# A change to a kernel

A Trainium2 kernel in raw Bass. Each change is traced through the code before it is run; then its result is given, and at the end why.

## The inputs

The reference program's inputs, by name, type and shape:

~~~text
x: float32 [12500, 256]
src: int32 [212500]
dst: int32 [212500]
L0_gnn_W_gcn: float32 [256, 64]
L0_gnn_b_gcn: float32 [64]
L0_gnn_g0: float32 [64]
L0_gnn_beta0: float32 [64]
L0_gnn_W1: float32 [64, 256]
L0_gnn_a_src1: float32 [4, 64]
L0_gnn_a_dst1: float32 [4, 64]
L0_gnn_b1: float32 [256]
L0_gnn_g1: float32 [256]
L0_gnn_beta1: float32 [256]
L0_gnn_W2: float32 [256, 256]
L0_gnn_a_src2: float32 [4, 64]
L0_gnn_a_dst2: float32 [4, 64]
L0_gnn_b2: float32 [256]
L0_gnn_g2: float32 [256]
L0_gnn_beta2: float32 [256]
L0_ffn_gamma: float32 [256]
L0_ffn_beta: float32 [256]
L0_ffn_Wr: float32 [256, 8]
L0_ffn_br: float32 [8]
L0_ffn_W1: float32 [8, 256, 512]
L0_ffn_b1: float32 [8, 512]
L0_ffn_W2: float32 [8, 512, 256]
L0_ffn_b2: float32 [8, 256]
~~~

## The kernel

This version passes the check below. Parts that the changes do not touch are left out, as marked.

~~~python
from contextlib import ExitStack
import concourse.bass as bass
from concourse import mybir
P = 128
F32 = mybir.dt.float32
BF16 = mybir.dt.bfloat16
I32 = mybir.dt.int32
U32 = mybir.dt.uint32
ALU = mybir.AluOpType
ACT = mybir.ActivationFunctionType
AX = mybir.AxisListType.X
MAX = bass.bass_isa.ReduceOp.max
HEADS, HID = 4, 64
FEAT = HEADS * HID
ROW = FEAT + HEADS
WIDE = FEAT + 2 * HEADS
CH = 4
GE = CH * P
RING = 4
# ... lines 20 to 48 left out
class Mem:
# ... lines 50 to 52 left out
    def sb(self, name, shape, dt=F32):
        return self.ctx.enter_context(self.nc.sbuf_tensor(self.stage + name, shape, dt))
    def ps(self, name, shape=(P, 512), dt=F32):
        return self.ctx.enter_context(self.nc.psum_tensor(self.stage + name, list(shape), dt))
# ... lines 57 to 65 left out
class Shapes:
    def __init__(self, n, e, experts, hidden):
# ... lines 68 to 71 left out
        self.NG = -(-e // GE)
        self.LAST = e - (self.NG - 1) * GE
# ... lines 74 to 83 left out
def wait(eng, sem, count):
    if not isinstance(count, int) or count > 0:
        eng.wait_ge(sem, count)
# ... lines 87 to 99 left out
def build_constants(nc, M, K, S):
# ... lines 101 to 103 left out
    count_i = M.sb("count_i", [P, P], I32)
    count = M.sb("count", [P, P])
    part_i = M.sb("part_i", [P, 1], I32)
# ... lines 107 to 109 left out
    K.update(ident=ident, ones=ones, zeros=zeros, count=count, part=part, eps=eps, real=real)
    filled, counted = M.sem("const_filled"), M.sem("const_counted")
    with nc.Block() as block:
# ... lines 113 to 121 left out
        def _(dve):
# ... lines 123 to 126 left out
            dve.tensor_copy(count[:, :], count_i[:, :])
# ... lines 128 to 130 left out
def build_edge_tables(nc, M, K, S, src, dst, mod_rows):
    N, E, NG, NT, GT, LAST = S.N, S.E, S.NG, S.NT, S.GT, S.LAST
    src_t = M.sb("src_t", [P, NG, CH], I32)
    mod_t = M.sb("mod_t", [P, NG, CH])
    win_t = M.sb("win_t", [P, NG, CH])
    first_w = M.sb("first_w", [P, NG], I32)
    in_first = M.sb("in_first", [P, NG])
    in_next = M.sb("in_next", [P, NG])
    spread_ok = M.sb("spread_ok", [1, 1], I32)
    lw = M.sb("lead_w", [GT, NT])
    K.update(src_t=src_t, mod_t=mod_t, win_t=win_t, first_w=first_w, in_first=in_first, in_next=in_next,
# ... lines 142 to 146 left out
    with ExitStack() as scope:
        T = Mem(nc, scope)
        raw_d = T.sb("raw_d", [GT, NT, GE], I32)
        raw_s = T.sb("raw_s", [GT, NT, GE], I32)
        win_i = T.sb("win_i", [GT, NT, GE], I32)
        mod_i = T.sb("mod_i", [GT, NT, GE], I32)
        flat = K["feat"][0:GT, :, :].rearrange("p w f -> p (w f)")
        f_dst, f_src, f_win = [flat[:, n * NT * GE:(n + 1) * NT * GE].rearrange("p (t e) -> p t e", t=NT)
                               for n in range(3)]
        f_mod = T.sb("f_mod", [GT, NT, GE])
        b_mod = T.sb("b_mod", [GT, NT, GE], BF16)
        least = T.sb("least", [GT, NT])
        most = T.sb("most", [GT, NT])
        least_i = T.sb("least_i", [GT, NT], I32)
        lw_i = T.sb("lw_i", [GT, NT], I32)
        lm_i = T.sb("lm_i", [GT, NT], I32)
# ... lines 163 to 168 left out
        nowhere = T.sb("nowhere", [1, GE])
        turn = [T.ps(f"turn{i}") for i in range(2)]
        def rows(x, t, full):
            return x[t * GT * GE:(t * GT + full) * GE].rearrange("(g e) -> g e", e=GE)
        @nc_block(nc)
        def _(block):
            @block.sync
            def _(sp):
                for raw, x, got in ((raw_d, dst, loaded_d), (raw_s, src, loaded_s)):
                    if raw is raw_s:
                        sp.wait_ge(filled, 1)
                    for t in range(NT):
                        full = GT if t < NT - 1 else GT - 1
                        if full:
                            sp.dma_start(raw[0:full, t, :], rows(x, t, full)).then_inc(got, 16)
                    tail = x[(NG - 1) * GE:E].rearrange("(a e) -> a e", a=1)
                    sp.dma_start(raw[GT - 1:GT, NT - 1, 0:LAST], tail).then_inc(got, 16)
                if LAST < GE:
                    before = dst[(NG - 1) * GE - (GE - LAST):(NG - 1) * GE].rearrange("(a e) -> a e", a=1)
                    sp.dma_start(raw_d[GT - 1:GT, NT - 1, LAST:GE], before).then_inc(loaded_d, 16)
# ... lines 189 to 191 left out
                if LAST < GE:
                    sp.dma_start(f_mod[GT - 1:GT, NT - 1, LAST:GE], nowhere[0:1, LAST:GE]).then_inc(padded, 16)
# ... lines 194 to 200 left out
            def _(dve):
                link = Chain(dve, step)
                dve.memset(nowhere[:, :], NOWHERE)
                dve.wait_ge(loaded_d, 16 * (NT - (GT == 1) + 1 + (LAST < GE)))
# ... lines 205 to 219 left out
                dve.tensor_copy(lwb[:, :, :], lw[:, :].unsqueeze(2).to_broadcast([GT, NT, P]))
                dve.tensor_copy(lmb[:, :, :], lm[:, :].unsqueeze(2).to_broadcast([GT, NT, P]))
# ... lines 222 to 228 left out
                for t in range(NT):
                    g = slice(t * GT, (t + 1) * GT)
                    for f, out in ((f_src, src_t), (f_win, win_t), (f_mod, mod_t)):
                        dve.wait_ge(turned, n + 1)
                        v = turn[n % 2][:, 0:CH * GT].rearrange("p (c g) -> p g c", c=CH)
# ... lines 234 to 242 left out
            def _(pe):
                n = 0
                pe.wait_ge(rows_ready, 3)
                if LAST < GE:
                    pe.wait_ge(padded, 16)
                for t in range(NT):
                    for f in (f_src, f_win, f_mod):
                        if n >= 2:
                            pe.wait_ge(taken, n - 1)
                        for c in range(CH):
# ... lines 253 to 271 left out
def build_any_degrees(nc, M, K, S):
# ... lines 273 to 275 left out
    Q = 4 * CH
    with ExitStack() as scope:
        T = Mem(nc, scope)
        cb = T.sb("deg_count", [P, P], BF16)
        mb = T.sb("deg_mod", [P, NG * CH], BF16)
        wb = T.sb("deg_win", [P, NG * CH], BF16)
# ... lines 282 to 284 left out
        acc = T.ps("deg_ps")
        @nc_block(nc)
        def _(block):
            @block.vector
            def _(dve):
                def program(dve):
                    link = Chain(dve, step)
                    dve.memset(zb[:, :], 0.0).then_inc(built, 1)
                    dve.tensor_copy(cb[:, :], K["count"][:, :])
                    dve.tensor_copy(mb[:, :], K["mod_t"][:, :, :].rearrange("p g c -> p (g c)"))
                    link(dve.tensor_copy(wb[:, :], K["win_t"][:, :, :].rearrange("p g c -> p (g c)")))
                    def hots(i, b):
# ... lines 297 to 299 left out
                        dve.tensor_tensor(hot_m[:, b, :, :], cb[:, :].unsqueeze(1).to_broadcast([P, Q, P]),
                                          mb[:, at].unsqueeze(2).to_broadcast([P, Q, P]), ALU.is_equal)
                        dve.tensor_tensor(hot_w[:, b, :, :], cb[:, 0:NW].unsqueeze(1).to_broadcast([P, Q, NW]),
                                          wb[:, at].unsqueeze(2).to_broadcast([P, Q, NW]),
# ... lines 304 to 327 left out
def build_gcn_input(nc, M, K, S, x, W_gcn, mod_rows):
    N, NW, NWP, TAIL, WB, NB, NG = S.N, S.NW, S.NWP, S.TAIL, S.WB, S.NB, S.NG
    EIGHT = 8
# ... lines 331 to 340 left out
    with ExitStack() as scope:
        T = Mem(nc, scope)
        wg = T.sb("w_gcn", [P, 2, HID])
# ... lines 344 to 349 left out
        mods = T.sb("gi_mods", [P, RING, EIGHT, GE], BF16)
        equal = T.sb("gi_equal", [P, MINE, GE], BF16)
        away = T.sb("gi_away", [P, EIGHT - MINE, GE], BF16)
        same = T.sb("gi_same", [P, EIGHT - MINE, GE], BF16)
        less_p = T.sb("gi_less_p", [P, 1])
        ps_t = [T.ps(f"gi_pt{i}") for i in range(2)]
        ps_o = [T.ps(f"gi_po{i}") for i in range(2)]
        @nc_block(nc)
        def _(block):
            @block.sync
            def _(sp):
# ... lines 361 to 367 left out
                def spread(i, c):
# ... lines 369 to 371 left out
                    rows = mod_rows[bass.ds(o * EIGHT, EIGHT), :].rearrange("(a g) e -> a (g e)", a=1)
                    sp.dma_start(mods[:, c, :, :].rearrange("p g e -> p (g e)"),
                                 rows.to_broadcast([P, EIGHT * GE])).then_inc(mods_in[c], 16)
                pace(sp, NO, [(spread, 0)], RING)
            @block.vector
            def _(dve):
# ... lines 378 to 396 left out
                def takes(i, c):
                    for slot in range(2):
# ... lines 399 to 401 left out
                        dve.tensor_scalar(feat[:, bass.ds(w, 1), 0:HID].squeeze(1), ps_o[slot][:, 0:HID],
# ... lines 403 to 414 left out
                if S.LAST < GE:
# ... lines 416 to 445 left out
            def _(pe):
                pe.wait_ge(w_in, 16)
                linear(pe, K, S, 2, stage, ps_t, xt, ps_o, wg, HID, staged, turned, copied, product, placed)
def build_fast_degrees(nc, M, K, S):
    NG, NW, NT, GT = S.NG, S.NW, S.NT, S.GT
# ... lines 451 to 453 left out
    with ExitStack() as scope:
        T = Mem(nc, scope, "fd_")
# ... lines 456 to 458 left out
        rows = T.sb("rows", [GT, NT, 2, P])
        ps_t = [T.ps(f"pt{i}") for i in range(2)]
        acc = T.ps("acc")
        @nc_block(nc)
        def _(block):
            @block.vector
            def _(dve):
                def program(dve):
# ... lines 467 to 469 left out
                    dve.wait_ge(windows, 1)
                    for side, w in enumerate((K["lead_w"], next_w)):
                        dve.tensor_tensor(at[:, :, side, :],
                                          K["count"][0:GT, 0:NW].unsqueeze(1).to_broadcast([GT, NT, NW]),
                                          w[:, :].unsqueeze(2).to_broadcast([GT, NT, NW]), ALU.is_equal)
                    for t in range(NT):
                        dve.wait_ge(turned, t + 1)
                        dve.tensor_copy(rows[:, t, :, :], ps_t[t % 2][0:GT, 0:2 * P].rearrange(
                            "g (s p) -> g s p", s=2)).then_inc(taken, 1)
                    dve.wait_ge(done, 1)
                    dve.tensor_copy(K["deg"][:, :], acc[:, 0:NW])
                when(dve, ok, True, program)
            @block.tensor
            def _(pe):
                def program(pe):
                    pe.wait_ge(masked, 1)
                    for t in range(NT):
                        wait(pe, taken, t - 1)
                        for side in range(2):
                            mm = pe.transpose(ps_t[t % 2][0:GT, side * P:(side + 1) * P],
                                              share[:, side, t * GT:(t + 1) * GT], K["ident"][:, :])
                        mm.then_inc(turned, 1)
                    pe.wait_ge(taken, NT)
                    for t in range(NT):
                        for side in range(2):
                            mm = pe.matmul(acc[:, 0:NW], rows[:, t, side, :], at[:, t, side, :],
                                           start=(t + side == 0), stop=(t == NT - 1 and side == 1))
                    mm.then_inc(done, 1)
                when(pe, ok, True, program)
def build_gcn_table(nc, M, K, S, table):
    NW, WB, NB = S.NW, S.WB, S.NB
    feat = K["feat"]
    dinv = K["dinv"]
    step, rooted, placed, stored = [M.sem("gt_" + n) for n in "step rooted placed stored".split()]
    with nc.Block() as block:
        @block.vector
        def _(dve):
            link = Chain(dve, step)
            link(dve.tensor_scalar(K["deg"][:, :], K["deg"][:, :], 1.0, 1.0, ALU.add, ALU.max))
            dve.wait_ge(rooted, 1)
            link(dve.reciprocal(dinv[:, :], K["deg"][:, :]))
            for b in range(NB):
                v = feat[:, b * WB:(b + 1) * WB, 0:HID]
                dve.tensor_tensor(v, v, dinv[:, b * WB:(b + 1) * WB].unsqueeze(2).to_broadcast([P, WB, HID]),
                                  ALU.mult).then_inc(placed, 1)
        @block.scalar
        def _(act):
            act.wait_ge(step, 1)
            act.activation(K["deg"][:, :], K["deg"][:, :], ACT.Sqrt).then_inc(rooted, 1)
        @block.sync
        def _(sp):
            for b in range(NB):
                sp.wait_ge(placed, b + 1)
                rows = table[b * WB * P:(b + 1) * WB * P, :].rearrange("(w p) f -> p w f", p=P)
                sp.dma_start(rows, feat[:, b * WB:(b + 1) * WB, 0:HID]).then_inc(stored, 16)
            sp.wait_ge(stored, 16 * NB)
def linear(pe, K, S, parts, stage, ps_t, xt, ps_o, weights, width, staged, turned, copied, product, placed):
    def turn(i, c):
        w, slot = 2 * i + c, c % 2
        pe.wait_ge(staged, w + 1)
        wait(pe, copied, w - 1)
        for k in range(parts):
            mm = pe.transpose(ps_t[slot][:, k * P:k * P + P], stage[:, slot, k * P:k * P + P], K["ident"][:, :])
        mm.then_inc(turned, 1)
    def multiply(i, c):
        w, slot = 2 * i + c, c % 2
        pe.wait_ge(copied, w + 1)
        wait(pe, placed, w - 1)
        for k in range(parts):
            mm = pe.matmul(ps_o[slot][:, 0:width], xt[:, slot, k * P:k * P + P], weights[:, k, 0:width],
                           start=(k == 0), stop=(k == parts - 1))
# ... lines 541 to 550 stand in the diff
    return B
def fast_edges(L, M, K, S, B, table, mod_rows, width, gat):
    NG = S.NG
    feat = K["feat"]
    idx_staged, begun = M.sem(L + "idx_staged"), M.sem(L + "begun")
    rows_in = [M.sem(f"{L}rows_in{j}") for j in range(RING)]
    hot_built, summed, added = M.sem(L + "hot_built"), M.sem(L + "summed"), M.sem(L + "added")
    if gat:
        mod_in = [M.sem(f"{L}mod_in{j}") for j in range(RING)]
        tab_staged, near_made = M.sem(L + "tab_staged"), M.sem(L + "near_made")
        logit_step, weighed, msg_made = M.sem(L + "logit_step"), M.sem(L + "weighed"), M.sem(L + "msg_made")
    rows_used = msg_made if gat else summed
    def gather(pool):
        def group(i, c):
            g = RING * i + c
            pool.wait_ge(idx_staged, g + 1)
            wait(pool, rows_used, g - 3)
            pool.sem_inc(begun, 1)
            for k in range(CH):
                pool.indirect_dma_start(B["rows"][:, c, k, :], None, table,
                                        bass.IndirectOffsetOnAxis(ap=B["idx"][:, c, k:k + 1], axis=0)
                                        ).then_inc(rows_in[c], 16)
        pace(pool, NG, [(group, 0)], RING)
    def send_mods(sp):
        def group(i, c):
            g = RING * i + c
            wait(sp, hot_built, g - 3)
            sp.dma_start(B["mod"][:, c, :], mod_rows[one(g), :].to_broadcast([P, GE])).then_inc(mod_in[c], 16)
        pace(sp, NG, [(group, 0)], RING)
    def act_program(act):
        regs = [act.alloc_register(f"{L}act_w{j}") for j in range(RING)]
        def stage(i, c):
            j, g = c % RING, RING * i + c
            wait(act, rows_in[j], 64 * (i + c // RING))
            act.copy(B["idx"][:, j, :], at1(K["src_t"], g)).then_inc(idx_staged, 1)
            if not gat:
                return
            wait(act, near_made, g - 3)
            if j == 0:
                act.load(regs, K["first_w"][0:1, bass.ds(g, RING)])
            w = act.snap(regs[j], min_val=0, max_val=S.NW - 1)
            for side, mask in enumerate(("in_first", "in_next")):
                ins = act.activation(B["tab"][:, j, side, :], K["tab24"][:, bass.ds(w + side, 1), :].squeeze(1),
                                     ACT.Copy, scale=K[mask][:, one(g)])
            ins.then_inc(tab_staged, 1)
        def weigh(i, c):
# ... lines 597 to 602 stand in the diff
        def look(i, c):
            j, g, b = c % RING, RING * i + c, c % 2
            pe.wait_ge(hot_built, g + 1)
            pe.wait_ge(tab_staged, g + 1)
            wait(pe, logit_step, 4 * (g - 2) + 1)
            for k in range(CH):
                for side in range(2):
                    mm = pe.matmul(B["ps_near"][b][:, 24 * k:24 * k + 24], B["hot_t"][:, j, k * P:(k + 1) * P],
                                   B["tab"][:, j, side, :], start=(side == 0), stop=(side == 1))
            mm.then_inc(near_made, 1)
        def total(i, c):
            j, g, b = c % RING, RING * i + c, c % 2
            if gat:
                pe.wait_ge(msg_made, g + 1)
            else:
                pe.wait_ge(hot_built, g + 1)
                pe.wait_ge(rows_in[j], 64 * (i + c // RING + 1))
            wait(pe, added, g - 1)
            for k in range(CH):
                rhs = B["msg"][:, b, k, :] if gat else B["rows"][:, j, k, :]
                mm = pe.matmul(B["ps_sum"][b][:, 0:width], B["hot"][:, j, k, :], rhs, start=(k == 0),
                               stop=(k == CH - 1))
            mm.then_inc(summed, 1)
        pace(pe, NG, [(total, 1), (look, 3)] if gat else [(total, 0)], RING)
    def dve_program(dve):
        regs = [dve.alloc_register(f"{L}dve_w{j}") for j in range(RING)]
        def add(i, c):
            g, b = RING * i + c, c % 2
            if c % RING == 0:
                dve.load(regs, K["first_w"][0:1, bass.ds(g, RING)])
            w = dve.snap(regs[c % RING], min_val=0, max_val=S.NW - 1)
            dve.wait_ge(summed, g + 1)
            wait(dve, added, g)
            for side, mask in enumerate(("in_first", "in_next")):
                to = feat[:, bass.ds(w + side, 1), 0:width].squeeze(1)
                ins = dve.scalar_tensor_tensor(out=to, in0=B["ps_sum"][b][:, 0:width],
                                               scalar=K[mask][:, one(g)], in1=to, op0=ALU.mult,
                                               op1=ALU.add)
            ins.then_inc(added, 1)
        def hots(i, c):
            j, g = c % RING, RING * i + c
            wait(dve, summed, g - 3)
            if gat:
# ... lines 646 to 652 stand in the diff
            j, g, b = c % RING, RING * i + c, c % 2
            near, logit = B["near"][:, b, :, :], B["logit"][:, b, :, :]
            dve.wait_ge(near_made, g + 1)
            link = Chain(dve, logit_step, 4 * g)
            link(dve.tensor_reduce(near, B["ps_near"][b][:, 0:24 * CH].rearrange("p (c v s) -> p c v s", c=CH, s=3),
                                   AX, ALU.add))
            dve.wait_ge(rows_in[j], 64 * (i + c // RING + 1))
            link(dve.tensor_tensor(logit, B["rows"][:, j, :, FEAT:ROW], near[:, :, 0:HEADS], ALU.add))
            link(dve.scalar_tensor_tensor(out=logit, in0=logit, scalar=SLOPE, in1=logit, op0=ALU.mult, op1=ALU.max))
            dve.tensor_tensor(logit, logit, near[:, :, HEADS:2 * HEADS], ALU.subtract).then_inc(logit_step, 1)
        def messages(i, c):
            j, g, b = c % RING, RING * i + c, c % 2
# ... lines 665 to 671 stand in the diff
    return dict(gather=gather, send_mods=send_mods, act=act_program, pe=pe_program, dve=dve_program)
def general_buffers(T, gat):
    G = dict(rel=T.sb("rel", [P, CH]), win=T.sb("win_now", [P, 1]))
    if gat:
        G.update(relb=T.sb("relb", [P, CH, P]), hot_t=T.sb("hot_tf", [P, GE]), ps_rel=T.ps("ps_rel"),
                 ps_as=T.ps("ps_as"), asb=T.sb("asb", [P, CH, P]), top=T.sb("top", [P, 1]),
                 masked=T.sb("masked", [P, GE]))
    return G
def any_edges(L, M, K, S, B, G, table, width, gat, maxima=False):
    NG, NW = S.NG, S.NW
    feat = K["feat"]
    names = ("step", "rows_in", "spread", "looked", "weighed", "summed", "window", "begun")
    step, rows_in, spread, looked, weighed, summed, window, begun = [M.sem(L + "any_" + n) for n in names]
    STEPS = 5 + 4 * HEADS if maxima else 11 if gat else 4
    rel, win = G["rel"], G["win"]
    def pairs(eng, body):
        with eng.Fori(0, NW) as w:
            with eng.Fori(0, NG) as g:
                body(w, g, w * NG + g)
    def gather(pool):
        def pair(w, g, n):
            pool.wait_ge(step, STEPS * n + 2)
            pool.sem_inc(begun, 1)
            for k in range(CH):
                pool.indirect_dma_start(B["rows"][:, 0, k, :], None, table,
                                        bass.IndirectOffsetOnAxis(ap=B["idx"][:, 0, k:k + 1], axis=0)
                                        ).then_inc(rows_in, 16)
        pairs(pool, pair)
    def act_program(act):
        def pair(w, g, n):
            act.wait_ge(step, STEPS * n + 9)
            act.activation(B["msg"][:, 0, :, FEAT:ROW], B["logit"][:, 0, :, :], ACT.Exp).then_inc(weighed, 1)
        if gat and not maxima:
            pairs(act, pair)
    def pe_program(pe):
        def row_of(ps, cols):
            for k in range(CH):
                mm = pe.matmul(ps[:, k * P:(k + 1) * P], cols[:, k, :], K["ident"][:, :], start=True, stop=True)
            return mm
        def pair(w, g, n):
            if gat:
                pe.wait_ge(step, STEPS * n + 3)
                row_of(G["ps_rel"], G["relb"]).then_inc(spread, 1)
            if maxima:
                for h in range(HEADS):
                    pe.wait_ge(step, STEPS * n + (6 + 4 * h))
                    row_of(G["ps_as"], G["asb"]).then_inc(looked, 1)
                return
            if gat:
                pe.wait_ge(step, STEPS * n + 5)
                for k in range(CH):
                    mm = pe.matmul(B["ps_near"][0][:, 8 * k:8 * k + 8], G["hot_t"][:, k * P:(k + 1) * P],
                                   at1(K["near_tab"], w), start=True, stop=True)
                mm.then_inc(looked, 1)
            pe.wait_ge(step, STEPS * n + (STEPS - 1))
            pe.wait_ge(rows_in, 64 * n + 64)
            for k in range(CH):
                rhs = B["msg"][:, 0, k, :] if gat else B["rows"][:, 0, k, :]
                mm = pe.matmul(B["ps_sum"][0][:, 0:width], B["hot"][:, 0, k, :], rhs, start=(k == 0),
                               stop=(k == CH - 1))
            mm.then_inc(summed, 1)
        pairs(pe, pair)
    def dve_program(dve):
        count = K["count"][:, :].unsqueeze(1).to_broadcast([P, CH, P])
        relc = rel[:, :].unsqueeze(2).to_broadcast([P, CH, P])
        def largest(link, w, n):
            link(dve.tensor_scalar(G["hot_t"][:, :], G["ps_rel"][:, :], K["part"][:, 0:1], None, ALU.is_equal))
            link(dve.tensor_scalar(G["hot_t"][:, :], G["hot_t"][:, :], 1.0, 1.0e30, ALU.subtract, ALU.mult))
            dve.wait_ge(rows_in, 64 * n + 64)
            for h in range(HEADS):
                a_s = B["rows"][:, 0, :, FEAT + h:FEAT + h + 1].to_broadcast([P, CH, P])
                link(dve.tensor_copy(G["asb"][:, :, :], a_s))
                dve.wait_ge(looked, HEADS * n + (h + 1))
                link(dve.tensor_tensor(G["masked"][:, :], G["ps_as"][:, :], G["hot_t"][:, :], ALU.add))
                link(dve.tensor_reduce(G["top"][:, :], G["masked"][:, :], AX, ALU.max))
                to = K["shift_src"][:, one(w), h:h + 1].squeeze(1)
                link(dve.tensor_tensor(to, to, G["top"][:, :], ALU.max))
        def sums(link, w, n):
            link(dve.tensor_tensor(B["hot"][:, 0, :, :], count, relc, ALU.is_equal))
            if gat:
                near = B["ps_near"][0][:, 0:8 * CH].rearrange("p (c v) -> p c v", c=CH)
                logit = B["logit"][:, 0, :, :]
                dve.wait_ge(spread, n + 1)
                link(dve.tensor_scalar(G["hot_t"][:, :], G["ps_rel"][:, :], K["part"][:, 0:1], None,
                                       ALU.is_equal))
                dve.wait_ge(looked, n + 1)
                dve.wait_ge(rows_in, 64 * n + 64)
                link(dve.tensor_tensor(logit, B["rows"][:, 0, :, FEAT:ROW], near[:, :, 0:HEADS], ALU.add))
                link(dve.scalar_tensor_tensor(out=logit, in0=logit, scalar=SLOPE, in1=logit, op0=ALU.mult,
                                              op1=ALU.max))
                link(dve.tensor_tensor(logit, logit, near[:, :, HEADS:2 * HEADS], ALU.subtract))
                link(dve.tensor_scalar(logit, logit, 0.0, None, ALU.min))
                dve.wait_ge(weighed, n + 1)
                out = B["msg"][:, 0, :, 0:FEAT].rearrange("p c (h f) -> p c h f", h=HEADS)
                rows = B["rows"][:, 0, :, 0:FEAT].rearrange("p c (h f) -> p c h f", h=HEADS)
                link(dve.tensor_tensor(out, rows, B["msg"][:, 0, :, FEAT:ROW].unsqueeze(3).to_broadcast(
                    [P, CH, HEADS, HID]), ALU.mult))
            dve.wait_ge(summed, n + 1)
            to = feat[:, one(w), 0:width].squeeze(1)
            link(dve.tensor_tensor(to, to, B["ps_sum"][0][:, 0:width], ALU.add))
        dve.memset(win[:, :], -1.0).then_inc(window, 1)
        with dve.Fori(0, NW) as w:
            dve.wait_ge(window, w + 1)
            dve.tensor_scalar(win[:, :], win[:, :], 1.0, None, ALU.add).then_inc(window, 1)
            with dve.Fori(0, NG) as g:
                n = w * NG + g
                link = Chain(dve, step, STEPS * n)
                dve.wait_ge(window, w + 2)
                dve.tensor_copy(B["idx"][:, 0, :], at1(K["src_t"], g))
                link(dve.tensor_scalar(rel[:, :], at1(K["win_t"], g), win[:, 0:1], float(P), ALU.subtract,
                                       ALU.mult))
                link(dve.tensor_tensor(rel[:, :], rel[:, :], at1(K["mod_t"], g), ALU.add))
                if gat:
                    link(dve.tensor_copy(G["relb"][:, :, :], relc))
                if maxima:
                    dve.wait_ge(spread, n + 1)
                    largest(link, w, n)
                else:
                    sums(link, w, n)
    return dict(gather=gather, act=act_program, pe=pe_program, dve=dve_program)
def build_edges(nc, L, M, K, S, table, mod_rows, width, gat, flag):
    with ExitStack() as scope:
        T = Mem(nc, scope, L)
        B = edge_buffers(T, width, gat)
        G = general_buffers(T, gat)
        fast = fast_edges(L, M, K, S, B, table, mod_rows, width, gat)
        slow = any_edges(L, M, K, S, B, G, table, width, gat)
        begun = M.sem(L + "self_messages")
        def either(eng, one_way, other_way):
            ok = eng.value_load(flag[0:1, 0:1], min_val=0, max_val=1)
            with eng.If(ok != 0):
                one_way(eng)
            if other_way:
                with eng.Else():
                    other_way(eng)
        with nc.Block() as block:
            @block.gpsimd
            def _(pool):
                either(pool, fast["gather"], slow["gather"])
            @block.scalar
            def _(act):
                either(act, fast["act"], slow["act"] if gat else None)
            @block.tensor
            def _(pe):
# ... lines 816 to 826 stand in the diff
                def _(sp):
                    either(sp, fast["send_mods"], None)
def build_attention(nc, L, M, K, S, table):
    NW, NWP, NG = S.NW, S.NWP, S.NG
    feat = K["feat"]
    step, ranged, all_max, selfed = M.sem(L + "att_step"), M.sem(L + "att_ranged"), M.sem(L + "att_max"), M.sem(L + "att_self")
    shift, near = K["shift_src"], K["near_tab"]
    flag = M.sb(L + "flag", [1, 1], I32)
    a_s = feat[:, :, FEAT:ROW]
    a_d = feat[:, :, ROW:WIDE]
    with ExitStack() as scope:
        T = Mem(nc, scope, L + "att_")
        own = T.sb("own_range", [P, 2 * HEADS])
        all_ = T.sb("all_range", [P, 2 * HEADS])
        least = T.sb("least_as", [P, HEADS])
        span = T.sb("span", [P, HEADS])
        widest = T.sb("widest_span", [P, 1])
        okf = T.sb("ok_f", [1, 2])
        with nc.Block() as block:
            @block.gpsimd
            def _(pool):
                pool.wait_ge(ranged, 1)
                pool.partition_all_reduce(all_[:, :], own[:, :], P, MAX).then_inc(all_max, 1)
            @block.vector
            def _(dve):
                link = Chain(dve, step)
                by_head = feat[:, 0:NW, FEAT:ROW].rearrange("p w h -> p h w")
                dve.tensor_reduce(own[:, 0:HEADS], by_head, AX, ALU.max)
                link(dve.tensor_reduce(least[:, :], by_head, AX, ALU.min))
                dve.tensor_scalar(own[:, HEADS:2 * HEADS], least[:, :], -1.0, None, ALU.mult).then_inc(ranged, 1)
                dve.wait_ge(all_max, 1)
                dve.tensor_copy(shift[:, :, :], all_[:, 0:HEADS].unsqueeze(1).to_broadcast([P, NWP, HEADS]))
                link(dve.tensor_tensor(span[:, :], all_[:, 0:HEADS], all_[:, HEADS:2 * HEADS], ALU.add))
                dve.tensor_copy(okf[:, 1:2], K["spread_ok"][:, :])
                link(dve.tensor_reduce(widest[:, :], span[:, :], AX, ALU.max))
                link(dve.tensor_scalar(okf[:, 0:1], widest[0:1, :], SAFE, None, ALU.is_le))
                dve.tensor_tensor(flag[:, :], okf[:, 0:1], okf[:, 1:2], ALU.mult)
    with ExitStack() as scope:
        T = Mem(nc, scope, L + "att_")
        B = dict(idx=T.sb("idx", [P, 1, CH], I32), rows=T.sb("rows", [P, 1, CH, ROW]))
        G = general_buffers(T, True)
        own_max = any_edges(L + "max_", M, K, S, B, G, table, ROW, True, maxima=True)
        begun = M.sem(L + "att_begun")
        with nc.Block() as block:
            @block.gpsimd
            def _(pool):
                when(pool, flag, False, own_max["gather"])
            @block.tensor
            def _(pe):
                when(pe, flag, False, own_max["pe"])
            @block.vector
            def _(dve):
                def program(dve):
                    dve.tensor_copy(shift[:, 0:NW, :], feat[:, 0:NW, FEAT:ROW]).then_inc(begun, 1)
                    dve.wait_ge(begun, 1)
                    own_max["dve"](dve)
                when(dve, flag, False, program)
    with ExitStack() as scope:
        T = Mem(nc, scope, L + "att_")
        own_l = T.sb("own_logit", [P, NWP, HEADS])
        own_w = T.sb("own_weight", [P, NWP, HEADS])
        rest = T.sb("tab_rest", [P, NWP, 2 * HEADS])
        part = K["tab24"][:, :, :].rearrange("p w (v s) -> p w v s", s=3)
        with nc.Block() as block:
            @block.scalar
            def _(act):
                act.wait_ge(step, 9)
                act.activation(own_w[:, :, :], own_l[:, :, :], ACT.Exp).then_inc(selfed, 1)
            @block.vector
            def _(dve):
                link = Chain(dve, step, 4)
# ... lines 898 to 914 left out
def build_batch_norm(nc, L, M, K, S, F, bias, gamma, beta, gat):
    N, NW, WB, NB = S.N, S.NW, S.WB, S.NB
# ... lines 917 to 924 left out
    with ExitStack() as scope:
        T = Mem(nc, scope, L)
# ... lines 927 to 933 left out
        ps_m, ps_v = T.ps("ps_mean"), T.ps("ps_var")
        def batch(b):
            return feat[:, bass.ds(b * WB, WB), 0:F]
        def every(v):
            return v[:, :].unsqueeze(1).to_broadcast([P, WB, F])
# ... lines 939 to 941 left out
        def total(dve, out, ps):
            return dve.tensor_reduce(out, ps[:, 0:Q * F].rearrange("p (q f) -> p f q", q=Q), AX, ALU.add)
        with nc.Block() as block:
            @block.sync
            def _(sp):
                for to, x in ((bias_b, bias), (scale, gamma), (offset, beta)):
                    sp.dma_start(to[:, 0:F], x.rearrange("(a f) -> a f", a=1).to_broadcast([P, F])
                                 ).then_inc(params, 16)
            @block.vector
            def _(dve):
                dve.wait_ge(params, 48)
                if gat:
                    dve.reciprocal(rec[:, :, :], feat[:, 0:NW, FEAT:ROW]).then_inc(rec_made, 1)
                    dve.wait_ge(rec_made, 1)
                STEPS = 0 if gat else 2
                with dve.Fori(0, NB) as b:
                    if gat:
                        v = batch(b).rearrange("p w (h f) -> p w h f", h=HEADS)
                        dve.tensor_tensor(v, v, rec[:, bass.ds(b * WB, WB), :].unsqueeze(3).to_broadcast(
                            [P, WB, HEADS, HID]), ALU.mult).then_inc(shaped, 1)
                    else:
                        chain = Chain(dve, step, STEPS * b)
                        chain(dve.tensor_tensor(batch(b), batch(b), K["dinv"][:, bass.ds(b * WB, WB)].unsqueeze(
                            2).to_broadcast([P, WB, F]), ALU.mult))
# ... lines 966 to 972 left out
                if gat:
# ... lines 974 to 1017 left out
            def _(pe):
                for n, (ps, done) in enumerate(((ps_m, meaned), (ps_v, varied))):
                    pe.matmul(ps[:, 0:Q * F], K["zeros"][:, 0:P], K["zeros"][:, 0:Q * F], start=True, stop=False)
                    def add_pairs(i, c):
                        b = 2 * i + c
                        pe.wait_ge(paired, n * NB + b + 1)
                        for j in range(0, HALF, Q):
                            mm = pe.matmul(ps[:, 0:Q * F], K["ones"][:, :],
# ... lines 1026 to 1029 left out
                    pe.matmul(ps[:, 0:Q * F], K["zeros"][:, 0:P], K["zeros"][:, 0:Q * F], start=False, stop=True
                              ).then_inc(done, 1)
def build_gat_input(nc, L, M, K, S, F, elu, W, a_src, a_dst, table):
    NW, WB, NB = S.NW, S.WB, S.NB
# ... lines 1034 to 1040 left out
    with ExitStack() as scope:
        T = Mem(nc, scope, L)
# ... lines 1043 to 1051 left out
        ps_t = [T.ps(f"pt{i}") for i in range(2)]
        ps_o = [T.ps(f"po{i}") for i in range(2)]
        ps_w, ps_a = T.ps("pw"), T.ps("pa")
        with nc.Block() as block:
            @block.sync
            def _(sp):
                sp.dma_start(w[0:KF, :, 0:FEAT], W.rearrange("(k p) f -> p k f", p=KF)).then_inc(w_in, 16)
                sp.wait_ge(cleared, 1)
                with nc.allow_non_contiguous_dma(reason="a head's 64 values down the partitions"):
                    for h in range(HEADS):
                        rows = slice(HID * (h % 2), HID * (h % 2) + HID)
                        for q, a in enumerate((a_src, a_dst)):
                            col = q * HEADS + h
                            sp.dma_start(heads[rows, h // 2, col:col + 1],
                                         a[h:h + 1, :].rearrange("a f -> f a")).then_inc(w_in, 16)
                for b in range(NB):
                    sp.wait_ge(placed, (b + 1) * WB)
                    rows = table[b * WB * P:(b + 1) * WB * P, :].rearrange("(w p) f -> p w f", p=P)
                    sp.dma_start(rows, feat[:, b * WB:(b + 1) * WB, 0:ROW]).then_inc(stored, 16)
# ... lines 1071 to 1114 left out
            def _(act):
                def expo(i, c):
# ... lines 1117 to 1119 left out
                    act.activation(ex[:, slot, :], clp[:, slot, :], ACT.Exp).then_inc(exped, 1)
# ... lines 1121 to 1149 left out
def build_gnn(nc, M, K, S, x, src, dst, W_gcn, gcn, gats):
    mod_rows = nc.dram_tensor("mod_rows", (S.NG, GE), BF16).ap()
    table0 = nc.dram_tensor("gcn_table", (S.NW * P, HID), F32).ap()
# ... lines 1153 to 1155 left out
    with ExitStack() as scope:
        T = Mem(nc, scope)
# ... lines 1158 to 1170 left out
        build_edges(nc, "gcn_", T, K, S, table0, mod_rows, HID, False, K["spread_ok"])
        build_batch_norm(nc, "gcn_", T, K, S, HID, *gcn, gat=False)
        Mem.clear_signals(nc)
        for n, (W, a_src, a_dst, bias, gamma, beta) in enumerate(gats):
            L = f"gat{n}_"
            table = nc.dram_tensor(L + "table", (S.NW * P, ROW), F32).ap()
            build_gat_input(nc, L, T, K, S, W.shape[0], n > 0, W, a_src, a_dst, table)
            flag = build_attention(nc, L, T, K, S, table)
            build_edges(nc, L, T, K, S, table, mod_rows, ROW, True, flag)
            build_batch_norm(nc, L, T, K, S, FEAT, bias, gamma, beta, gat=True)
            Mem.clear_signals(nc)
def build_ffn_input(nc, M, K, S, x, gamma, beta, Wr, br, xn_rows):
    N, NW, WB, NB, TAIL, EX = S.N, S.NW, S.WB, S.NB, S.TAIL, S.EX
# ... lines 1184 to 1190 left out
    with ExitStack() as scope:
        T = Mem(nc, scope, "ffi_")
# ... lines 1193 to 1201 left out
        ps_t = [T.ps(f"pt{i}") for i in range(2)]
        ps_l = [T.ps(f"pl{i}") for i in range(2)]
        def body(b):
            return feat[:, b * WB:(b + 1) * WB, 0:FEAT]
        def every(v):
            return v[:, :].unsqueeze(1).to_broadcast([P, WB, v.shape[1]])
# ... lines 1208 to 1212 left out
        with nc.Block() as block:
            @block.sync
            def _(sp):
                for to, v in ((gm, gamma), (bt, beta), (brb, br)):
                    sp.dma_start(to[:, :], v.rearrange("(a f) -> a f", a=1).to_broadcast(
# ... lines 1218 to 1227 left out
                def store(b):
                    sp.wait_ge(staged, b + 1)
                    rows = xn_rows[b * WB * P:(b + 1) * WB * P, :].rearrange("(w p) f -> p w f", p=P)
                    sp.dma_start(rows, z[:, b % Z, :, :]).then_inc(stored[b % Z], 16)
# ... lines 1232 to 1293 left out
            def _(act):
                def expo(b):
# ... lines 1296 to 1301 left out
                    act.activation(zb, zb, ACT.Exp, scale=-1.0).then_inc(exped, 1)
# ... lines 1303 to 1336 left out
def build_routing(nc, M, K, S, W1):
# ... lines 1338 to 1343 left out
    with ExitStack() as scope:
        T = Mem(nc, scope, "route_")
        hots = [T.sb(f"hot{n}", [P, NW, EX]) for n in range(2)]
# ... lines 1347 to 1349 left out
        num_i, num, num_b = T.sb("num_i", [P, NUM], I32), T.sb("num", [P, NUM]), T.sb("num_b", [P, NUM], BF16)
        tri = T.sb("tri", [P, P])
        both = T.sb("both", [P, NW, EX])
# ... lines 1353 to 1358 left out
        tok_i, base = T.sb("tok_i", [P, EX], I32), T.sb("base", [P, EX])
        past, which = T.sb("past", [1, NS, EX - 1]), T.sb("which", [1, NS])
        slot_f, slot_i = T.sb("slot_f", [P, NW, 2]), T.sb("slot_i", [P, NW, 2], I32)
        chunk_i, place_i = T.sb("chunk_i", [P, NW, 2], I32), T.sb("place_i", [P, NW, 2], I32)
        chunk, place = T.sb("chunk", [P, NW, 2]), T.sb("place", [P, NW, 2])
        hot = T.sb("hot", [P, RING, 2, P], BF16)
# ... lines 1365 to 1369 left out
        ps_own = [T.ps(f"own{i}") for i in range(2)]
        ps_pre = [T.ps(f"pre{i}") for i in range(2)]
        ps_p, ps_w = T.ps("p"), T.ps("w")
        def half(v, i):
            return v[:, i * HALF:(i + 1) * HALF, :]
        def halves(ps, i):
            return ps[i][:, 0:HALF * EX].rearrange("p (w e) -> p w e", e=EX)
        def choose(dve, link):
            lg, eq, score = K["logits"], slot, picked
            def by_expert(v):
                return v.unsqueeze(2).to_broadcast([P, NW, EX])
            count8 = K["count"][:, 0:EX].unsqueeze(1).to_broadcast([P, NW, EX])
            for n, hot in enumerate(hots):
# ... lines 1383 to 1387 left out
                link(dve.tensor_tensor(hot[:, :, :], score[:, :, :], by_expert(first[:, :]), ALU.is_equal))
                if n == 0:
                    link(dve.scalar_tensor_tensor(out=lg[:, :, :], in0=hot[:, :, :], scalar=-1.0e30,
# ... lines 1391 to 1396 left out
        with nc.Block() as block:
            @block.scalar
            def _(act):
                act.wait_ge(apart, 1)
                act.activation(ge[:, :], diff[:, :], ACT.Exp).then_inc(weighed, 1)
                def scales(i, b):
                    w = RING * i + b
                    act.wait_ge(matched, w + 1)
                    act.activation(hot_p[:, b, :, :], hot[:, b, :, :], ACT.Copy, scale=K["part"][:, 0:1])
                    for n in range(2):
                        ins = act.activation(hot_w[:, b, n, :], hot[:, b, n, :], ACT.Copy,
# ... lines 1408 to 1420 left out
            def _(pe):
# ... lines 1422 to 1428 left out
                for ps in (ps_p, ps_w):
                    pe.matmul(ps[:, 0:NS], K["zeros"][:, 0:P], K["zeros"][:, 0:NS], start=True, stop=False)
# ... lines 1431 to 1437 left out
                for ps in (ps_p, ps_w):
                    mm = pe.matmul(ps[:, 0:NS], K["zeros"][:, 0:P], K["zeros"][:, 0:NS], start=False, stop=True)
                mm.then_inc(token_in, 1)
            @block.vector
            def _(dve):
                link = Chain(dve, step)
                choose(dve, link)
                dve.tensor_scalar(tri[:, :], K["count"][:, :], K["part"][:, 0:1], None, ALU.is_gt).then_inc(tri_in, 1)
# ... lines 1446 to 1473 left out
                dve.tensor_tensor(past[:, :, :], num[0:1, 0:NS].unsqueeze(2).to_broadcast([1, NS, EX - 1]),
                                  end[0:1, 0:EX - 1].unsqueeze(1).to_broadcast([1, NS, EX - 1]), ALU.is_ge)
# ... lines 1476 to 1483 left out
                link(dve.tensor_tensor(slot[:, :, :], slot[:, :, :],
                                       base[:, :].unsqueeze(1).to_broadcast([P, NW, EX]), ALU.add))
# ... lines 1486 to 1493 left out
                def marks(i, b):
                    w = RING * i + b
                    wait(dve, used, w - (RING - 1))
                    for n in range(2):
                        at = at1(place, w)[:, n:n + 1]
                        dve.tensor_scalar(hot[:, b, n, :], num_b[:, 0:P], at, None, ALU.is_equal)
# ... lines 1500 to 1518 left out
def build_experts(nc, M, K, S, b1, W2, b2, xn_rows, y_rows):
    EX, HD, NS = S.EX, S.HD, S.NS
    HB = HD // P
    with ExitStack() as scope:
        T = Mem(nc, scope, "ffn_")
# ... lines 1524 to 1528 left out
        idx = T.sb("idx", [P, RING], I32)
        row = T.sb("row", [P, RING], I32)
# ... lines 1531 to 1534 left out
        ps_t = [T.ps(f"pt{i}") for i in range(2)]
        ps_h = [T.ps(f"ph{i}") for i in range(2)]
        ps_y = [T.ps(f"py{i}") for i in range(2)]
        names = "w2_in b1_in b1_turned b1_got staged begun turned fed up acted down rowed placed".split()
        (w2_in, b1_in, b1_turned, b1_got, staged, begun, turned, fed, up, acted, down,
# ... lines 1540 to 1542 left out
        with nc.Block() as block:
            @block.sync
            def _(sp):
                sp.dma_start(b1r[:, :], b1.rearrange("e (k p) -> (e k) p", p=P)).then_inc(b1_in, 16)
                for e in range(EX):
                    sp.dma_start(w2[:, e, :, :], W2[e].rearrange("(k p) f -> p k f", p=P)).then_inc(w2_in, 16)
                    sp.dma_start(b2b[:, e, :], b2[e:e + 1, :].to_broadcast([P, FEAT])).then_inc(w2_in, 16)
            @block.gpsimd
            def _(pool):
                def gather(i, c):
# ... lines 1553 to 1555 left out
                    pool.sem_inc(begun, 1)
                    pool.indirect_dma_start(xg[:, j, :], None, xn_rows,
                                            bass.IndirectOffsetOnAxis(ap=idx[:, j:j + 1], axis=0)
                                            ).then_inc(gathered[j], 16)
                def scatter(i, c):
# ... lines 1561 to 1563 left out
                    pool.sem_inc(begun, 1)
# ... lines 1565 to 1608 left out
            def _(act):
                def stage(i, c):
                    j, s = c % RING, RING * i + c
                    wait(act, gathered[j], 16 * (i + c // RING))
                    act.copy(idx[:, j:j + 1], K["token_of"][:, one(s)]).then_inc(staged, 1)
# ... lines 1614 to 1656 left out
def build_combine(nc, M, K, S, y_rows, out):
# ... lines 1658 to 1662 left out
    with ExitStack() as scope:
        T = Mem(nc, scope, "mix_")
        rows = T.sb("rows", [P, RING, 2, 2, FEAT])
        with nc.Block() as block:
            @block.sync
            def _(sp):
                def load(i, c):
                    t = RING * i + c
                    wait(sp, added, 2 * (t - (RING - 1)))
                    for n in range(2):
                        sp.dma_start(rows[:, c, n, :, :], y_rows[bass.ds(n * NW * P + t * 2 * P, 2 * P), :].rearrange(
# ... lines 1674 to 1676 left out
            def _(dve):
                def mix(i, c):
                    t = RING * i + c
                    dve.wait_ge(loaded[c], 32 * (i + 1))
                    for n, done in enumerate((joined, added)):
                        for j in range(2):
# ... lines 1683 to 1686 left out
                            dve.scalar_tensor_tensor(out=v, in0=rows[:, c, n, j, :],
                                                     scalar=K[f"weight{n + 1}"][:, one(w)], in1=v,
# ... lines 1689 to 1700 left out
def build(nc, x, src, dst, gnn, ffn, out):
    W_gcn, b_gcn, g0, beta0, W1, a_src1, a_dst1, b1, g1, beta1, W2, a_src2, a_dst2, b2, g2, beta2 = gnn
    gamma, beta, Wr, br, F1, c1, F2, c2 = ffn
    S = Shapes(x.shape[0], src.shape[0], Wr.shape[1], F1.shape[2])
    xn_rows = nc.dram_tensor("xn_rows", (S.NW * P, FEAT), F32).ap()
    y_rows = nc.dram_tensor("y_rows", ((2 * S.NW + S.NS) * P, FEAT), F32).ap()
    with ExitStack() as ctx:
        M, K = Mem(nc, ctx), {}
        build_gnn(nc, M, K, S, x, src, dst, W_gcn, (b_gcn, g0, beta0),
                  [(W1, a_src1, a_dst1, b1, g1, beta1), (W2, a_src2, a_dst2, b2, g2, beta2)])
        K["token_of"] = M.sb("token_of", [P, S.NS], I32)
        K["row_of"] = M.sb("row_of", [P, S.NS], I32)
        K["expert_of"] = M.sb("expert_of", [1, S.NS], I32)
        for n in (1, 2):
            K[f"weight{n}"] = M.sb(f"weight{n}", [P, S.NW])
# ... lines 1716 to 1744 left out
~~~

## The check

Each version is built for the chip and then run in the instruction-level simulator with its race detector on. The run must end, and the outputs must be finite and agree with the reference within bounds. A version can fail by a data race, a semaphore race, a deadlock, NaN or inf, wrong values, a read of memory that it has not written, or a refusal by the build. The simulator fills memory that was never written with NaN and refuses most reads of bytes that still belong to an earlier tile. The race detector takes semaphore waits and drains, with what follows from them, as order. Queue order serves between TensorE's matmuls and transposes, except in the row-tile case below; on another engine it does not order a compute instruction's write after an earlier compute instruction's read, whatever the distance. It also counts as data races, when nothing orders them, two engines on one PSUM bank and 32-partition quadrant, reads included; two matmuls from different row tiles of one tiling mode into one bank and quadrant; and two Pool instructions in which different Q7 cores both read or both write the same 16 partitions, the cores being counted from each operand's start partition. A wait on an engine's compute instruction covers its earlier compute instructions. Most reads of SBUF or PSUM bytes last written under another tensor's name are refused, padding included.

## Change 1, to the kernel above

~~~diff
--- before.py
+++ after.py
@@ -541,10 +541,12 @@
         mm.then_inc(product, 1)
     pace(pe, S.NW, [(turn, 1), (multiply, 0)])
 def edge_buffers(T, width, gat):
-    B = dict(idx=T.sb("idx", [P, RING, CH], I32), rows=T.sb("rows", [P, RING, CH, width]),
+    side = T.ps("side")
+    B = dict(count=side[:, 0:P], idx=T.sb("idx", [P, RING, CH], I32), rows=T.sb("rows", [P, RING, CH, width]),
              hot=T.sb("hot", [P, RING, CH, P]), ps_sum=[T.ps(f"ps_sum{i}") for i in range(2)])
     if gat:
-        B.update(mod=T.sb("mod", [P, RING, GE], BF16), hot_t=T.sb("hot_t", [P, RING, GE], BF16),
+        B.update(weight=side[:, P:P + 2 * CH * HEADS].rearrange("p (b c h) -> p b c h", b=2, c=CH),
+                 mod=T.sb("mod", [P, RING, GE], BF16), hot_t=T.sb("hot_t", [P, RING, GE], BF16),
                  tab=T.sb("tab", [P, RING, 2, 24], BF16), near=T.sb("near", [P, 2, CH, 2 * HEADS]),
                  logit=T.sb("logit", [P, 2, CH, HEADS]), msg=T.sb("msg", [P, 2, CH, ROW]),
                  ps_near=[T.ps(f"ps_near{i}") for i in range(2)])
@@ -597,6 +599,7 @@
             g = RING * i + c
             act.wait_ge(logit_step, 4 * g + 4)
             wait(act, summed, g - 1)
+            act.activation(B["weight"][:, c % 2, :, :], B["logit"][:, c % 2, :, :], ACT.Exp)
             act.activation(B["msg"][:, c % 2, :, FEAT:ROW], B["logit"][:, c % 2, :, :], ACT.Exp).then_inc(weighed, 1)
         pace(act, NG, [(weigh, 2), (stage, RING + 2)] if gat else [(stage, RING)], RING)
     def pe_program(pe):
@@ -646,7 +649,7 @@
                 wait(dve, near_made, g - 3)
                 dve.wait_ge(mod_in[j], 16 * (i + c // RING + 1))
                 dve.tensor_scalar(B["hot_t"][:, j, :], B["mod"][:, j, :], K["part"][:, 0:1], None, ALU.is_equal)
-            dve.tensor_tensor(B["hot"][:, j, :, :], K["count"][:, :].unsqueeze(1).to_broadcast([P, CH, P]),
+            dve.tensor_tensor(B["hot"][:, j, :, :], B["count"].unsqueeze(1).to_broadcast([P, CH, P]),
                               at1(K["mod_t"], g).unsqueeze(2).to_broadcast([P, CH, P]),
                               ALU.is_equal).then_inc(hot_built, 1)
         def logits(i, c):
@@ -665,7 +668,7 @@
             dve.wait_ge(weighed, g + 1)
             rows = B["rows"][:, j, :, 0:FEAT].rearrange("p c (h f) -> p c h f", h=HEADS)
             out = B["msg"][:, b, :, 0:FEAT].rearrange("p c (h f) -> p c h f", h=HEADS)
-            w = B["msg"][:, b, :, FEAT:ROW].unsqueeze(3).to_broadcast([P, CH, HEADS, HID])
+            w = B["weight"][:, b, :, :].unsqueeze(3).to_broadcast([P, CH, HEADS, HID])
             dve.tensor_tensor(out, rows, w, ALU.mult).then_inc(msg_made, 1)
         steps = [(messages, 1), (add, -1), (logits, 2), (hots, 3)] if gat else [(add, 0), (hots, 3)]
         pace(dve, NG, steps, RING)
@@ -816,11 +819,13 @@
                 either(pe, fast["pe"], slow["pe"])
             @block.vector
             def _(dve):
+                dve.tensor_copy(B["count"], K["count"][:, :]).then_inc(begun, 1)
+                dve.wait_ge(begun, 1)
                 if gat:
                     body = K["feat"][:, 0:S.NW, 0:FEAT].rearrange("p w (h f) -> p w h f", h=HEADS)
                     dve.tensor_tensor(body, body, K["feat"][:, 0:S.NW, FEAT:ROW].unsqueeze(3).to_broadcast(
                         [P, S.NW, HEADS, HID]), ALU.mult).then_inc(begun, 1)
-                    dve.wait_ge(begun, 1)
+                    dve.wait_ge(begun, 2)
                 either(dve, fast["dve"], slow["dve"])
             if gat:
                 @block.sync
~~~

### Trace

1. The hunks in order.
- `edge_buffers`: new PSUM tensor `side`, [128, 512] fp32, one bank. `B["count"]` is `side[:, 0:128]`.
- Same function, gat only: `B["weight"]` is `side[:, 128:160]`, viewed [P, 2, 4, 4].
- `weigh` on ScalarE: an added Exp writes `B["weight"][:, c % 2]` with no increment, ahead of the Exp that increments `weighed`.
- `hots` on VectorE: first input moves from `K["count"]` (SBUF) to `B["count"]` (PSUM).
- `messages` on VectorE: `w` moves from `B["msg"][..., FEAT:ROW]` to `B["weight"]`.
- `build_edges` on VectorE: a copy `K["count"]` to `B["count"]` increments `begun`; the waits become 1, then 2 for gat.

2. PSUM space. Each default `T.ps` is 512 fp32, 2 KiB, one bank. For gat: `side` 1, `ps_sum` 2, `ps_near` 2, `ps_rel` 1, `ps_as` 1, total 7 of 8. For gcn: 1 + 2 = 3. The lines that allocate in the outer scope of `build_gnn` (1158 to 1170) are left out; the printed ones give 7, which fits.

3. Operand legality. The copy writes fp32 into PSUM from VectorE, and the Exp writes fp32 into PSUM from ScalarE; both are 4-byte writes. `hots` has one PSUM input (`count`) and one SBUF input (`mod_t`). `messages` has `rows` in SBUF and `w` in PSUM. Each VectorE instruction takes one PSUM tensor input at most. The view needs 2·4·4 = 32 columns, and `P:P + 2 * CH * HEADS` is 128:160. Nothing printed gives the build a reason to refuse.

4. Is `count` written before it is read? `dve.tensor_copy(B["count"], ...).then_inc(begun, 1)` is followed by `dve.wait_ge(begun, 1)`, ahead of `either(dve, ...)`, so every `hots` read follows the completed write under the name `side`. In gat the self-message multiply raises `begun` to 2 and the wait is 2. This `begun` is `L + "self_messages"`, separate from the pool's `L + "begun"`. Only VectorE increments it, and the first wait sits before the second increment is issued, so each wait has one possible source.

5. Is `weight` written before it is read? `messages(g)` waits `weighed >= g + 1`. The increment hangs on the second Exp of `weigh(g)`, and a wait on an engine's compute instruction covers its earlier compute ones, so the added Exp is covered. The added Exp reads `logit` after `act.wait_ge(logit_step, 4 * g + 4)`, and the later overwrite of `logit` slot b by `logits(g+2)` follows `messages(g)` on VectorE if the lead numbers set the order, hence follows the wait on `weighed`. The values equal those in `msg[..., FEAT:ROW]`.

6. Reuse of slot b of `weight`. `weigh(g)` overwrites what `messages(g-2)` read. `wait(act, summed, g - 1)` means `total(0..g-2)` finished, and `total(g-2)` waited `msg_made >= g - 1`, which `messages(g-2)` raises. For g = 2: `summed >= 1`, `total(0)`, `msg_made >= 1`, `messages(0)`. For the last g the same chain holds. The address-level reuse is ordered.

7. The bank. `count` (bytes 0 to 511) and both `weight` slots (bytes 512 to 575 and 576 to 639) lie in one 2 KiB bank on all 128 partitions, so all four quadrants. The Trainium skill, page "PSUM — Partial Sum Buffer", states that two engines on one bank and quadrant collide even at disjoint columns, and that the guard has to be by bank rather than by address. The check counts this as a data race. So each ScalarE write to `weight` has to be ordered against every VectorE read in `hots` and `messages`, whichever slot.

8. VectorE order. The body of `pace` is left out. The steps are `(messages, 1), (add, -1), (logits, 2), (hots, 3)`; the leads and the waits of the form `g - 3` fit a trip t that issues `messages(t+1)`, `add(t-1)`, `logits(t+2)`, `hots(t+3)`. Starting at t = -3: `hots(0)`; `logits(0)`, `hots(1)`; `messages(0)`, `logits(1)`, `hots(2)`; `messages(1)`, `logits(2)`, `hots(3)`; and so on.

9. First trip. `weigh(0)` waits `logit_step >= 4`, raised by the last instruction of `logits(0)`; `wait(act, summed, -1)` is skipped. Its first Exp writes `side[:, 128:144]`. VectorE goes on from `logits(0)` to `hots(1)`, whose waits are `summed >= -2` (skipped), `near_made >= -2` (skipped) and `mod_in[1] >= 16`, a DMA from the sync queue. None of these depends on `weighed`. `hots(1)` then reads `side[:, 0:128]`. In the other direction, `weigh(0)` knows VectorE only up to the end of `logits(0)`, which precedes `hots(1)`. The first VectorE wait on `weighed` is in `messages(0)`, after `hots(1)`. Nothing orders the ScalarE write and the VectorE read of that bank.

10. Middle trip, g = 5. `weigh(5)` is released by `logit_step >= 24` and `summed >= 4`. `summed >= 4` reaches back to `messages(3)`, earlier than `logits(5)`. `hots(6)` waits `summed >= 3`, `near_made >= 3` and `mod_in[2]`. `summed >= 3` reaches `msg_made >= 3`, so `weighed >= 3`, which is `weigh(2)`. `near_made` reaches ScalarE through `tab_staged`; `look(2)` needs `stage(2)`, issued well ahead of `weigh(5)`. The pair `weigh(5)` and `hots(6)` is unordered. On the last group no `hots` follows and the window is empty.

11. Does the finding hang on the exact order inside `pace`? The window runs from the end of `logits(g)` to the wait in `messages(g)`. With `logits` one lead ahead of `messages` and `hots` ahead of both, each steady trip holds one `hots`; it falls in some such window unless it is placed after `messages(g)` and before `logits(g+1)` in the same trip. The list order puts `hots` after `logits`, so it lies inside. In reversed list order `messages(g-1)` would read slot (g-1) % 2 after `logits(g)`, in the same bank and equally unordered with `weigh(g)`. Either order gives a conflict.

12. Remaining places. In the gcn call only VectorE touches `side`, so that layer is clean. The slow path uses `K["count"]` and `msg` and never touches `weight`; only the initial copy touches `side`, from VectorE alone. The only changed count is `begun`, whose waits VectorE's own earlier increments meet (step 4), so no deadlock arises. The fault needs the fast path in a gat layer, that is `flag != 0`, which depends on the input's spread and span; the fast path is the one built for ordinary inputs.

13. Weighing. The build should accept 7 banks and the operands. Written-before-read, slot reuse and the semaphore counts all close. The open fault is the shared bank `side`: the added `act.activation(B["weight"]...)` against the `hots` read of `B["count"]`, unordered on every schedule and met at `weigh(0)` against `hots(1)` in the first gat layer. The forecast is a data race of the PSUM bank kind; a pass would need the inputs to take the slow path in both gat layers.

Verdict before the run: it fails with a data race (chance of passing: 5 in 100).

### Result

The version failed with a data race.

~~~text
PsumBankConflict: PSUM bank conflict (core 0): Activation WRITE(gat0_side) and the earlier DVE READ(gat0_side) both use PSUM bank 0, partitions 0-31, and nothing orders them: the earlier instruction is DVE instruction #2105 and engine Activation is only synchronized with DVE instructions through #2103.
Prior Instruction I-4337 : DVE TensorTensor out=[dt.float32@gat0_hot_set+512:[[2048, 128], [1, 512]]] in=[dt.float32@gat0_side_set:[[512, 128], [0, 4], [1, 128]], dt.float32@mod_t_set+4:[[1664, 128], [1, 4], [0, 128]]] op=AluOpType.is_equal  update:S[gat0_hot_built]++1
Current Instruction I-3565 : ACT Activation wait:S[gat0_logit_step]>=4 out=[dt.float32@gat0_side_set+128:[[512, 128], [1, 16]]] in=[dt.float32@gat0_logit_set:[[32, 128], [1, 16]], 0, 1, 0] func=ActivationFunctionType.Exp 
~~~

## Trying a fix

Step 9 found this. The DVE read (#2105, `mod_t` at +4) is `hots(1)`; the Activation write at +128 behind `gat0_logit_step` >= 4 is `weigh(0)`, synchronized only through #2103, the end of `logits(0)`. `weight` needs a bank that `hots` never reads.

~~~diff
--- before.py
+++ after.py
@@ -546,5 +546,5 @@
              hot=T.sb("hot", [P, RING, CH, P]), ps_sum=[T.ps(f"ps_sum{i}") for i in range(2)])
     if gat:
-        B.update(weight=side[:, P:P + 2 * CH * HEADS].rearrange("p (b c h) -> p b c h", b=2, c=CH),
+        B.update(weight=T.ps("weight")[:, 0:2 * CH * HEADS].rearrange("p (b c h) -> p b c h", b=2, c=CH),
                  mod=T.sb("mod", [P, RING, GE], BF16), hot_t=T.sb("hot_t", [P, RING, GE], BF16),
                  tab=T.sb("tab", [P, RING, 2, 24], BF16), near=T.sb("near", [P, 2, CH, 2 * HEADS]),
~~~

`count` keeps `side`, touched by VectorE alone. In the new bank `weigh(g)` waits for `logits(g)`, which likely follows `messages(g-1)` in its trip, and `messages(g)` waits for `weighed`; so even the other slot's accesses are ordered. The gat total becomes 8 of 8 banks; `side` in bank 0 suggests that no outer tensor holds one. The left-out `pace` body and allocations are the remaining risks. Chance of passing: 91 in 100.

The patched version passed the check.

The pass confirms that the packing into `side` was the fault and that gat's eight banks fit. The order of `messages(g-1)` before `logits(g)`, on which the forecast rests for the other slot, is a guess at the left-out `pace`; the pass agrees with it. The patch cures the fault (not run on a chip) and adds no wait. It gives up the shared bank and spends gat's last one.

## Why change 1 failed

The rule, from the check and from the Trainium skill, "PSUM — Partial Sum Buffer", is that two engines on one bank and quadrant need ordering even at disjoint columns. In the original kernel `hots` read `K["count"]` and the Exp wrote `msg`, both in SBUF, where no bank rule applies.

By that page a chip is harmed when the accesses overlap in time: status 1004 and mostly wrong reads (not run).

The trace in hindsight. The deciding steps 7 and 9 hold: the bank rule, and the reported pair. Step 8 inferred the order inside the left-out `pace`; #2103 and #2105 agree with it for this trip, with one instruction between them, likely the `hot_t` compare. Steps 5, 10 and 11 rest on the same inference, and the reversed order was not run. Step 10 omits that `hots(6)` follows `messages(4)`, which waits `weighed >= 5`; that reaches `weigh(4)`, so the pair stays unordered. The first result settles the doubts of steps 2 and 12: the build accepted the banks, and gat0 took the fast path. The patched version shows that the bank step 2 left free could be used.

To carry over. When a change packs two buffers into one PSUM bank, list every engine that touches that bank and check that each cross-engine pair on a shared quadrant is ordered by waits or drains, or by what follows from them, including pairs at disjoint columns.
